# A change to a kernel

A Trainium2 kernel in Tile. Each change is traced through the code before it is run; then its result is given, and at the end why.

## The inputs

From the reference program:

~~~python
kernel_name = 'mk_seq_preln_d2_jaxref_r8_1dcbd8'
~~~

The reference program's inputs, by name, type and shape:

~~~text
L0_attn_x: float32 [8, 256, 128]
L0_attn_Wq: float32 [6, 128, 128]
L0_attn_Wk: float32 [6, 128, 128]
L0_attn_bq: float32 [6, 128]
L0_attn_bk: float32 [6, 128]
L0_attn_ln1_w: float32 [6, 128]
L0_attn_ln1_b: float32 [6, 128]
L0_attn_ln2_w: float32 [6, 128]
L0_attn_ln2_b: float32 [6, 128]
L0_attn_ln3_w: float32 [6, 128]
L0_attn_ln3_b: float32 [6, 128]
L0_attn_W1: float32 [6, 512, 128]
L0_attn_b1: float32 [6, 512]
L0_attn_W2: float32 [6, 128, 512]
L0_attn_b2: float32 [6, 128]
L0_ffn_router_DE: float32 [128, 8]
L0_ffn_w1_eDF: float32 [8, 128, 352]
L0_ffn_w3_eDF: float32 [8, 128, 352]
L0_ffn_w2_eFD: float32 [8, 352, 128]
L0_ffn_ws1_DF: float32 [128, 352]
L0_ffn_ws3_DF: float32 [128, 352]
L0_ffn_ws2_FD: float32 [352, 128]
L1_attn_ln_g: float32 [128]
L1_attn_ln_b: float32 [128]
L1_attn_in_proj_w: float32 [512, 128]
L1_attn_conv_w: float32 [256, 4]
L1_attn_conv_b: float32 [256]
L1_attn_x_proj_w: float32 [40, 256]
L1_attn_dt_proj_w: float32 [256, 8]
L1_attn_dt_proj_b: float32 [256]
L1_attn_A_log: float32 [256, 16]
L1_attn_D: float32 [256]
L1_attn_out_proj_w: float32 [128, 256]
L1_attn_res_scale: float32 []
L1_ffn_wqkv: float32 [2, 128, 1536]
L1_ffn_q_scale: float32 [2, 64]
L1_ffn_k_scale: float32 [2, 64]
L1_ffn_wo: float32 [2, 512, 128]
L1_ffn_ln_g: float32 [2, 128]
L1_ffn_ln_b: float32 [2, 128]
L1_ffn_w1: float32 [2, 128, 682]
L1_ffn_b1: float32 [2, 682]
L1_ffn_w2: float32 [2, 341, 128]
L1_ffn_b2: float32 [2, 128]
~~~

## The kernel

This version passes the check below. Parts that the changes do not touch are left out, as marked.

~~~python
from contextlib import ExitStack
import numpy as np
import concourse.bass as bass
import concourse.tile as tile
from concourse import mybir
from concourse._compat import with_exitstack
from concourse.masks import make_identity
F32 = mybir.dt.float32
BF16 = mybir.dt.bfloat16
I32 = mybir.dt.int32
AF = mybir.ActivationFunctionType
ALU = mybir.AluOpType
AX = mybir.AxisListType
PSUM = bass.MemoryType.PSUM
P = 128
NB = 8
T = 256
NC = T // P
# ... lines 19 to 26 left out
DEPTH1, HEADS1, DH1, WIN = 2, 8, 64, 64
INNER = HEADS1 * DH1
# ... lines 29 to 41 left out
def model_kernel(ctx: ExitStack, tc: tile.TileContext, A: dict, out: bass.AP):
    nc = tc.nc
    const = ctx.enter_context(tc.tile_pool(name="const", bufs=1))
    state = ctx.enter_context(tc.tile_pool(name="state", bufs=1))
    small = ctx.enter_context(tc.tile_pool(name="small", bufs=4))
# ... lines 47 to 83 left out
    wmoe = s_moe.enter_context(tc.tile_pool(name="wmoe", bufs=1, side="right"))
# ... lines 85 to 143 left out
    with ExitStack() as s0:
        wts = s0.enter_context(tc.tile_pool(name="wts", bufs=2))
        c0 = s0.enter_context(tc.tile_pool(name="c0", bufs=1))
        hp = s0.enter_context(tc.tile_pool(name="hp", bufs=2))
        wk = s0.enter_context(tc.tile_pool(name="wk", bufs=2))
        ep = s0.enter_context(tc.tile_pool(name="ep", bufs=4))
        mo = s0.enter_context(tc.tile_pool(name="mo", bufs=2))
        dgp = s0.enter_context(tc.tile_pool(name="dgp", bufs=4))
        ps_s = s0.enter_context(tc.tile_pool(name="ps_s", bufs=6, space=PSUM))
        ps_m = s0.enter_context(tc.tile_pool(name="ps_m", bufs=2, space=PSUM))
# ... lines 154 to 179 left out
        slots = {}
# ... lines 181 to 208 left out
        def plan(n, l, b):
# ... lines 210 to 213 left out
            def f_transpose():
                v["w"] = ws[l]
                v["h"] = hs[b]
                pt = ps_m.tile([P, NC, P], F32, name="pt", tag="m")
# ... lines 218 to 223 left out
            def f_qk():
                wa = v["w"][0]
                pqk = ps_m.tile([P, 2, T], F32, name="pqk", tag="m")
# ... lines 227 to 250 left out
            def s_matmul(k):
                ss = [ps_s.tile([P, 2, T], F32, name="s", tag="s") for g in range(4)]
# ... lines 253 to 286 left out
            def mix(c, part):
                if part == 0:
                    v["pacc", c] = ps_m.tile([P, T], F32, name="pacc", tag="m")
# ... lines 290 to 313 left out
            def r_transpose():
                pnw = ps_m.tile([P, NC, T], F32, name="pnw", tag="m")
# ... lines 316 to 325 left out
            def r_mix():
                psa = ps_m.tile([P, NC, P], F32, name="psa", tag="m")
# ... lines 328 to 354 left out
            def r_transpose2():
                pt = ps_m.tile([P, NC, P], F32, name="pt2", tag="m")
# ... lines 357 to 365 left out
            def r_ff1(half):
                if half == 0:
                    v["r"] = wk.tile([P, 4, T], F32, name="r", tag="r")
                pf = ps_m.tile([P, 2, T], F32, name="pf", tag="m")
# ... lines 370 to 381 left out
            def r_ff2():
                po = ps_m.tile([P, NC, P], F32, name="po", tag="m")
# ... lines 384 to 442 left out
        def sm(shape, name, bufs=2, dtype=F32):
            return mo.tile(shape, dtype, name=name, tag=name, bufs=bufs)
        def bank():
            return ps_s.tile([P, 2, T], F32, name="pe", tag="s").rearrange("p a t -> p (a t)")
        def small_bank():
            return ps_m.tile([P, 2, T], F32, name="pk", tag="m").rearrange("p a t -> p (a t)")
# ... lines 449 to 516 left out
                nc.vector.tensor_copy(v["at"], pl)
# ... lines 518 to 647 left out
                nc.tensor.matmul(v["py"], w2[:fn, NE, k, :], v["m", k][:fn], start=(k == 0), stop=(k == 2))
# ... lines 649 to 694 left out
    wlate = ctx.enter_context(tc.tile_pool(name="wlate", bufs=1))
# ... lines 696 to 708 left out
    qks = late("qks", [P, DEPTH1 * 2 * DH1], A["qks"].partition_broadcast(P))
    rot = late("rot", [P, 2, NC, 2, DH1], A["rot"])
# ... lines 711 to 713 left out
    with ExitStack() as s2:
        c2 = s2.enter_context(tc.tile_pool(name="c2", bufs=1))
        wk = s2.enter_context(tc.tile_pool(name="swk", bufs=2))
        ps_d = s2.enter_context(tc.tile_pool(name="ps_d", bufs=1, space=PSUM))
        ps_u = s2.enter_context(tc.tile_pool(name="ps_u", bufs=2, space=PSUM))
        ps_y = s2.enter_context(tc.tile_pool(name="ps_ym", bufs=1, space=PSUM))
        ps_m = s2.enter_context(tc.tile_pool(name="ps_mm", bufs=1, space=PSUM))
# ... lines 721 to 730 left out
        slots = {}
        def at(slot, order, fn):
            slots.setdefault(slot, []).append((order, len(slots[slot]) if slot in slots else 0, fn))
        def state_space(p, t0):
# ... lines 735 to 737 left out
            def bank():
                if p == 0:
                    return ps_u.tile([P, 2, T2], F32, name="pm", tag="u")[:, 0, :]
                return ps_m.tile([P, T2], F32, name="pm", tag="m")
# ... lines 742 to 888 left out
            def scan(n):
                da = das[(NU * p + n) % len(das)].rearrange("p h k t -> p (h k t)")
                pu = v["pu", n]
                nc.vector.tensor_tensor(pu, pu, v["bc", 0].unsqueeze(1).to_broadcast([P, 2, T2]), ALU.mult)
                h = wk.tile([P, 2, T2], F32, name="h", tag="h", bufs=3)
                nc.vector.tensor_tensor_scan(
                    h.rearrange("p h t -> p (h t)"), da, pu.rearrange("p h t -> p (h t)"), 0.0, ALU.mult, ALU.add
                )
                v["h", n] = h
            def weigh(n):
                hc = wk.tile([P, 2, T2], F32, name="hc", tag="hc", bufs=4)
                nc.gpsimd.tensor_tensor(hc, v["h", n], v["bc", 1].unsqueeze(1).to_broadcast([P, 2, T2]), ALU.mult)
                v["hc", n] = hc
            def skip(f):
                v["py", f] = ps_y.tile([P, T2], F32, name="py", tag="y")
                nc.tensor.matmul(v["py", f], dgd[:, f, :], v["xc"][:, f, :], start=True, stop=False)
            def sums(n):
                for k in range(4):
                    f, g, j = where(n + k // 2, k % 2)
                    nc.tensor.matmul(
                        v["py", f][32 * g : 32 * g + 32, :], ysel[:, j, :], v["hc", n + k // 2][:, k % 2, :],
                        start=False, stop=(j == 3),
                    )
            def gated(f):
                if f == 0:
                    v["y"] = wk.tile([P, 2, T2], F32, name="y", tag="y")
                nc.vector.tensor_tensor(v["y"][:, f, :], v["py", f], v["zs"][:, f, :], ALU.mult)
            def project():
                v["pp"] = bank()
                for c in range(4):
                    for f in range(2):
                        nc.tensor.matmul(
                            v["pp"][:, c * P : (c + 1) * P], v["y"][:, f, c * P : (c + 1) * P], outp[:, f, :],
                            start=(f == 0), stop=(f == 1),
                        )
            def residual():
                pp = v["pp"].rearrange("p (k n d) -> p k n d", k=2, n=NC)
                for k in range(2):
                    x = xs[2 * p + k]
                    nc.vector.scalar_tensor_tensor(x, pp[:, k], resc, x, ALU.mult, ALU.add)
            steps_ = [
                (-28, 6, collect), (-25, 5, pick), (-24, 5, stats), (-23, 5, scale), (-23, 6, again),
                (-22, 5, scale_again), (-22, 6, norm), (-21, 4, turn), (-20, 5, turned), (-20, 6, keep, 0), (-19, 6, keep, 1),
                (-9, 4, steps, 0), (-8, 5, parts, 0), (-8, 6, steps, 1), (-7, 5, parts, 1), (-7, 6, decay),
                (-7, 6, rows, 0), (-6, 4, rows_out, 0), (-6, 6, rows, 1), (-5, 4, rows_out, 1),
                (-6, 5, square, 0), (-6, 6, square, 1), (-6, 6, factor, 0), (-5, 5, square, 2), (-5, 6, factor, 1),
                (-5, 6, square, 3), (-4, 5, factor, 2), (-4, 6, factor, 3), (-4, 7, sum_), (-3, 4, times),
                (2, 2, skip, 0), (NU // 2 + 2, 6, skip, 1),
                (NU // 2 + 2, 4, gated, 0), (NU + 2, 4, gated, 1), (NU + 3, 3, project), (NU + 4, 4, residual),
            ]
            if p == 0:
                steps_ += [
                    (-19, 4, conv, 0), (-19, 5, silu, "pc", 0), (-18, 4, conv, 1), (-18, 5, silu, "pc", 1),
                    (-17, 4, gates, 0), (-17, 5, silu, "pz", 0), (-17, 6, gates, 1), (-17, 7, silu, "pz", 1), (-16, 4, exp_table),
                ]
            else:
                steps_ += [
                    (-19, 4, conv, 0), (-18, 5, raw, "pc", 0), (-17, 4, conv, 1), (-16, 5, raw, "pc", 1),
                    (-15, 4, gates, 0), (-14, 5, raw, "pz", 0), (-12, 6, gates, 1), (-11, 5, raw, "pz", 1),
                    (-10, 5, silu, "pc", 0), (-10, 5, silu, "pc", 1), (-10, 5, silu, "pz", 0), (-10, 5, silu, "pz", 1),
                    (-10, 5, exp_table),
                ]
            for n in range(NU):
                steps_ += [
                    (n - 2, 0, spread_dt, n, 0), (n - 1, 0, spread_u, n, 0),
                    (n - 2, 1, spread_dt, n, 1), (n - 1, 1, spread_u, n, 1),
                    (n - 2, 2, decays, n), (n, 2, scan, n), (n, 3, weigh, n),
                ]
                if n % 2 == 1:
                    steps_.append((n + 2, 3, sums, n - 1))
            for slot, order, fn, *args in steps_:
                at(t0 + slot, order, lambda fn=fn, args=args: fn(*args))
        for p in range(NB // 2):
            state_space(p, NU * p)
        for k, (t, src) in enumerate(late_loads):
            at(4 + k, 9, lambda t=t, src=src: nc.sync.dma_start(t, src))
        with tc.manual_schedule():
            for slot in sorted(slots):
                for _, _, fn in sorted(slots[slot], key=lambda x: x[:2]):
                    fn()
    with ExitStack() as s3:
        c3 = s3.enter_context(tc.tile_pool(name="c3", bufs=1))
        wk = s3.enter_context(tc.tile_pool(name="lwk", bufs=2))
        ps_s = s3.enter_context(tc.tile_pool(name="ps_sl", bufs=3, space=PSUM))
        ps_m = s3.enter_context(tc.tile_pool(name="ps_ml", bufs=5, space=PSUM))
        tabs = []
        lift = c3.tile([P, 1], F32, name="lift", tag="lift")
        nc.vector.memset(lift, 10.0 * LN2)
        H2 = DH1 // 2
        HF = P // 2
        qk4 = qks.rearrange("p (l a d) -> p l a d", l=DEPTH1, a=2)
        for l in range(DEPTH1):
            tb = c3.tile([P, 2, NC, 2, DH1], F32, name=f"tab{l}", tag=f"tab{l}")
            for c in range(NC):
                nc.vector.tensor_tensor(tb[:, 0, c], rot[:, 0, c], qk4[:, l], ALU.mult)
                nc.vector.tensor_tensor(tb[:, 1, c, :, 0:H2], rot[:, 1, c, :, 0:H2], qk4[:, l, :, H2:], ALU.mult)
                nc.vector.tensor_tensor(tb[:, 1, c, :, H2:], rot[:, 1, c, :, H2:], qk4[:, l, :, 0:H2], ALU.mult)
            tabs.append(tb)
        maskb = c3.tile([P, NC, 4, P], BF16, name="maskb", tag="maskb")
        nc.vector.tensor_copy(maskb, mask1.unsqueeze(2).to_broadcast([P, NC, 4, P]))
        identb = c3.tile([P, P], BF16, name="identb", tag="identb")
        nc.vector.tensor_copy(identb, ident)
        ys = []
        for b in range(NB):
            y = c3.tile([P, T + 1], F32, name=f"y{b}", tag=f"y{b}")
            nc.gpsimd.memset(y[HF:P, 0:1], 0.0)
            ys.append(y)
        SLOTS = 16
        slots = {}
        def at(slot, order, fn):
            slots.setdefault(slot, []).append((order, len(slots[slot]) if slot in slots else 0, fn))
        def mean_var(src, key):
            st = small.tile([P, NC, 6], F32, name="st", tag=f"lst{key}", bufs=2)
            mv = small.tile([P, NC, 2], F32, name="mv", tag=f"lmv{key}", bufs=2)
            for i in range(NC):
                nc.vector.bn_stats(st[:, i, :], src[:, i, :])
            for i in range(NC):
                nc.vector.bn_aggr(mv[:, i, :], st[:, i, :])
            return mv
        def inv_std(mv, key):
            rs = small.tile([P, NC], F32, name="rs", tag=f"lrs{key}", bufs=2)
            rsqrt(rs, mv[:, :, 1])
            return rs
        def normal(dst, src, mv, rs):
            for i in range(NC):
                nc.vector.tensor_scalar(
                    dst[:, i, :], src[:, i, :], mv[:, i, 0:1], rs[:, i : i + 1], ALU.subtract, ALU.mult
                )
        def transposed(src):
            pt = ps_m.tile([P, NC, P], F32, name="ptn", tag="m")
            for i in range(NC):
                nc.tensor.transpose(pt[:, i, :], src[:, i, :], ident)
            return pt
        def enter(b, t0):
            v = {}
            def stats():
                v["mv"] = mean_var(xs[b], 0)
            def scale():
                v["rs"] = inv_std(v["mv"], 0)
            def norm():
                v["y"] = wk.tile([P, NC, P], F32, name="yin", tag="yin")
                normal(v["y"], xs[b], v["mv"], v["rs"])
            def turn():
                v["pt"] = transposed(v["y"]).rearrange("p n t -> p (n t)")
            def store():
                nc.vector.tensor_copy(ys[b][0:HF, 0:T], v["pt"][0:HF, :])
                nc.vector.tensor_copy(ys[b][HF:P, 1 : T + 1], v["pt"][HF:P, :])
            for slot, order, fn in ((-6, 5, stats), (-5, 5, scale), (-4, 5, norm), (-3, 4, turn), (-2, 5, store)):
                at(t0 + slot, order, fn)
        def attention(l, b, t0):
            v = {}
            tb = tabs[l]
            yb = ys[b]
            def project(key, i, col):
                pq = ps_m.tile([P, INNER], F32, name="pq", tag="m")
                nc.tensor.matmul(
                    pq, yb[:, col : col + P], wqkv[:, l, i * INNER : (i + 1) * INNER], start=True, stop=True
                )
                v["p", key] = pq
            def value(key):
                vt = wk.tile([P, INNER], F32, name="v", tag=f"v{key}")
                if key == 1:
                    nc.gpsimd.tensor_copy(vt[0:HF, :], v["v", 0][HF:P, :])
                    nc.gpsimd.tensor_copy(vt[HF:P, :], v["v", 2][0:HF, :])
                else:
                    nc.scalar.copy(vt, v["p", key])
                v["v", key] = vt
            def square(c, i):
                sq = wk.tile([P, HEADS1, DH1], F32, name="sq", tag="sq")
                nc.scalar.activation(sq.rearrange("p h d -> p (h d)"), v["p", (c, i)], AF.Square)
                v["sq", c, i] = sq
            def rotate(c, i):
                pq = v["p", (c, i)].rearrange("p (h d) -> p h d", h=HEADS1)
                r1 = wk.tile([P, HEADS1, DH1], F32, name="r1", tag="r1", bufs=3)
                r2 = wk.tile([P, HEADS1, DH1], F32, name="r2", tag="r2", bufs=3)
                shf, shh = [P, HEADS1, DH1], [P, HEADS1, H2]
                nc.vector.tensor_tensor(r1, pq, tb[:, 0, c, i].unsqueeze(1).to_broadcast(shf), ALU.mult)
                nc.vector.tensor_tensor(
                    r2[:, :, 0:H2], pq[:, :, H2:], tb[:, 1, c, i, 0:H2].unsqueeze(1).to_broadcast(shh), ALU.mult
                )
                nc.vector.tensor_tensor(
                    r2[:, :, H2:], pq[:, :, 0:H2], tb[:, 1, c, i, H2:].unsqueeze(1).to_broadcast(shh), ALU.mult
                )
                v["r", c, i] = (r1, r2)
            def norms(c, i):
                if i == 1:
                    v["rn", c] = small.tile([P, 2, HEADS1], F32, name="rn", tag="rn", bufs=6)
                nc.vector.tensor_reduce(v["rn", c][:, i, :], v["sq", c, i], AX.X, ALU.add)
            def inverse(c):
                rn = v["rn", c]
                nc.vector.tensor_scalar(rn, rn, 1e-24, None, ALU.max)
                nc.scalar.activation(rn, rn, AF.Ln, scale=2.0**20)
                nc.scalar.activation(rn, rn, AF.Exp, scale=-0.5, bias=lift)
            def add(c, i):
                r1, r2 = v["r", c, i]
                nc.gpsimd.tensor_tensor(r1, r1, r2, ALU.add)
            def unit_keys(c):
                r1 = v["r", c, 1][0]
                nc.gpsimd.tensor_tensor(
                    r1, r1, v["rn", c][:, 1, :].unsqueeze(2).to_broadcast([P, HEADS1, DH1]), ALU.mult
                )
            def turn(c, i):
                flat = v["r", c, i][0].rearrange("p h d -> p (h d)")
                pt = ps_m.tile([P, 4, P], F32, name="ptq", tag="m")
                for k in range(4):
                    nc.tensor.transpose(pt[:, k, :], flat[:, k * P : (k + 1) * P], ident)
                v["pt", c, i] = pt
            def turned(c, i):
                if "qkt" not in v:
                    v["qkt"] = wk.tile([P, 2, 4, T], F32, name="qkt", tag="qkt")
                nc.scalar.copy(v["qkt"][:, i, :, c * P : (c + 1) * P], v["pt", c, i])
            def scores(c):
                ss = [ps_s.tile([P, 4, P], F32, name="sl", tag="s") for _ in range(2)]
                for s in ss:
                    nc.tensor.matmul(
                        s.rearrange("p j t -> p (j t)"), identb, maskb[:, c].rearrange("p j t -> p (j t)"),
                        start=True, stop=False,
                    )
                blocks = [(0, P, 0)] if c == 0 else [(0, HF, HF), (HF, HF, P)]
                for j in range(4):
                    for q0, nq, k0 in blocks:
                        for par in range(2):
                            rows = slice(HF * par, HF * par + HF)
                            nc.tensor.matmul(
                                ss[par][q0 : q0 + nq, j, :],
                                v["qkt"][rows, 0, j, c * P + q0 : c * P + q0 + nq],
                                v["qkt"][rows, 1, j, k0 : k0 + P],
                                start=False, stop=(j == 3),
                            )
                v["s", c] = ss
            def top(c):
                nm = small.tile([P, 2, 4], F32, name="nm", tag="nm", bufs=3)
                for par in range(2):
                    nc.vector.tensor_reduce(nm[:, par, :], v["s", c][par], AX.X, ALU.max, negate=True)
                rq = v["rn", c][:, 0, :].rearrange("p (j a) -> p a j", a=2)
                nc.vector.tensor_tensor(nm, nm, rq, ALU.mult)
                v["nm", c] = nm
            def expo(c, par):
                if par == 0:
                    v["e", c] = wk.tile([P, 2, 4, P], F32, name="el", tag="el")
                    v["rz", c] = small.tile([P, 2, 4], F32, name="rz", tag="rz", bufs=3)
                for j in range(4):
                    h = 2 * j + par
                    nc.scalar.activation(
                        v["e", c][:, par, j, :], v["s", c][par][:, j, :], AF.Exp,
                        scale=v["rn", c][:, 0, h : h + 1], bias=v["nm", c][:, par, j : j + 1],
                        accum_out=v["rz", c][:, par, j : j + 1],
                    )
            def divide(c, par):
                rz = v["rz", c][:, par, :]
                nc.vector.reciprocal(rz, rz)
                e = v["e", c][:, par]
                nc.gpsimd.tensor_tensor(e, e, rz.unsqueeze(2).to_broadcast([P, 4, P]), ALU.mult)
            def turn_e(c, par):
                pt = ps_m.tile([P, 4, P], F32, name="pte", tag="m")
                for j in range(4):
                    nc.tensor.transpose(pt[:, j, :], v["e", c][:, par, j, :], ident)
                v["pe", c, par] = pt
            def turned_e(c, par):
                if ("et", c) not in v:
                    v["et", c] = wk.tile([P, 2, 4, P], F32, name="et", tag="et")
                if par == 0:
                    nc.vector.tensor_copy(v["et", c][:, par], v["pe", c, par])
                else:
                    nc.scalar.copy(v["et", c][:, par], v["pe", c, par])
            def values(c):
                v["pav", c] = ps_m.tile([P, 4, P], F32, name="pav", tag="m")
                for j in range(4):
                    for q0, nq, key in [(0, P, 0)] if c == 0 else [(0, HF, 1), (HF, HF, 2)]:
                        for par in range(2):
                            hd = (2 * j + par) * DH1
                            nc.tensor.matmul(
                                v["pav", c][HF * par : HF * par + HF, j, q0 : q0 + nq],
                                v["v", key][:, hd : hd + DH1], v["et", c][:, par, j, q0 : q0 + nq],
                                start=True, stop=True,
                            )
            def valued(c):
                if c == 0:
                    v["ot"] = wk.tile([P, 4, T], F32, name="ot", tag="ot")
                    nc.scalar.copy(v["ot"][:, :, 0:P], v["pav", c])
                else:
                    nc.vector.tensor_copy(v["ot"][:, :, P:], v["pav", c])
            def out_proj():
                pn = ps_m.tile([P, T], F32, name="pn", tag="m")
                for k in range(4):
                    nc.tensor.matmul(pn, wo[:, l, k, :], v["ot"][:, k, :], start=(k == 0), stop=(k == 3))
                v["pn"] = pn
            def residual():
                for p0, off in ((0, 0), (HF, 1)):
                    y = yb[p0 : p0 + HF, off : off + T]
                    nc.vector.tensor_tensor(y, y, v["pn"][p0 : p0 + HF, :], ALU.add)
            for slot, order, fn, *args in (
                (0, 3, project, (0, 1), 1, 0), (1, 4, square, 0, 1), (1, 4, rotate, 0, 1), (2, 5, norms, 0, 1), (2, 6, add, 0, 1),
                (1, 3, project, (0, 0), 0, 0), (2, 4, square, 0, 0), (2, 4, rotate, 0, 0), (3, 5, norms, 0, 0), (3, 6, add, 0, 0),
                (4, 5, inverse, 0), (5, 6, unit_keys, 0),
                (2, 3, project, 0, 2, 0), (3, 4, value, 0),
                (3, 3, project, (1, 1), 1, P), (4, 4, square, 1, 1), (4, 4, rotate, 1, 1), (5, 5, norms, 1, 1), (5, 5, add, 1, 1),
                (4, 3, project, (1, 0), 0, P), (5, 4, square, 1, 0), (5, 4, rotate, 1, 0), (6, 5, norms, 1, 0), (6, 6, add, 1, 0),
                (7, 5, inverse, 1), (8, 6, unit_keys, 1),
                (6, 3, project, 2, 2, P), (7, 4, value, 2), (8, 6, value, 1),
                (5, 5, turn, 0, 0), (6, 5, turned, 0, 0), (7, 5, turn, 0, 1), (8, 3, turned, 0, 1),
                (8, 5, turn, 1, 0), (9, 4, turned, 1, 0), (10, 4, turn, 1, 1), (11, 4, turned, 1, 1),
                (9, 3, scores, 0), (10, 2, top, 0), (11, 3, expo, 0, 0), (12, 3, expo, 0, 1),
                (12, 3, scores, 1), (13, 2, top, 1), (14, 3, expo, 1, 0), (15, 3, expo, 1, 1),
                (12, 2, divide, 0, 0), (13, 3, divide, 0, 1), (13, 4, turn_e, 0, 0), (14, 4, turn_e, 0, 1),
                (14, 4, turned_e, 0, 0), (15, 2, turned_e, 0, 1), (16, 3, values, 0), (17, 3, valued, 0),
                (15, 2, divide, 1, 0), (16, 3, divide, 1, 1), (16, 4, turn_e, 1, 0), (17, 4, turn_e, 1, 1),
                (17, 3, turned_e, 1, 0), (18, 2, turned_e, 1, 1), (19, 3, values, 1), (20, 3, valued, 1),
                (21, 4, out_proj), (22, 4, residual),
            ):
                at(t0 + slot, order, lambda fn=fn, args=args: fn(*args))
        def feed_forward(l, b0, t0):
            v = {}
            def turn_in(k):
                y = ys[b0 + k][:, 0:T].rearrange("p (n t) -> p n t", n=NC)
                v["pt", k] = transposed(y)
            def stats(k):
                v["mv", k] = mean_var(v["pt", k], 1)
            def scale(k):
                v["rs", k] = inv_std(v["mv", k], 1)
            def norm(k):
                v["hk", k] = wk.tile([P, NC, P], F32, name="hk", tag="hk")
                normal(v["hk", k], v["pt", k], v["mv", k], v["rs", k])
            def turn_back(k):
                v["pb", k] = transposed(v["hk", k])
            def store(k):
                if k == 0:
                    v["hnt"] = wk.tile([P, 2 * T], F32, name="hnt", tag="hnt")
                nc.vector.tensor_scalar(
                    v["hnt"][:, k * T : (k + 1) * T], v["pb", k].rearrange("p n t -> p (n t)"),
                    colf[:, l, 6:7], colf[:, l, 7:8], ALU.mult, ALU.add,
                )
            def up(which, k):
                f0, fn = HCH[k]
                pg = ps_m.tile([P, 2 * T], F32, name=which, tag="m")
                w0 = f0 + (HID if which == "pg" else 0)
                nc.tensor.matmul(pg[:fn], wg1[:, l, w0 : w0 + fn], v["hnt"], start=True, stop=True)
                v[which, k] = pg
            def gelu():
                v["g"] = wk.tile([P, 3, 2 * T], F32, name="g", tag="g")
                for k, (f0, fn) in enumerate(HCH):
                    nc.scalar.activation(
                        v["g"][:fn, k, :], v["pg", k][:fn], AF.Gelu, bias=colf[:fn, l, 3 + k : 4 + k]
                    )
                nc.scalar.preload_act_table_set("natural_log_exp_and_others")
            def times(k):
                fn = HCH[k][1]
                nc.vector.scalar_tensor_tensor(
                    v["g"][:fn, k, :], v["pa", k][:fn], colf[:fn, l, k : k + 1], v["g"][:fn, k, :], ALU.add, ALU.mult
                )
            def down():
                pf = ps_m.tile([P, 2 * T], F32, name="pff", tag="m")
                for k, (f0, fn) in enumerate(HCH):
                    nc.tensor.matmul(pf, wg2[:fn, l, k, :], v["g"][:fn, k, :], start=(k == 0), stop=(k == 2))
                v["pf"] = pf
            def residual():
                for k in range(2):
                    y = ys[b0 + k]
                    if l == DEPTH1 - 1:
                        v["out", k] = wk.tile([P, NC, P], F32, name="yo", tag="yo")
                    for p0, off in ((0, 0), (HF, 1)):
                        ps = slice(p0, p0 + HF)
                        src = y[ps, off : off + T]
                        dst = src if l < DEPTH1 - 1 else v["out", k].rearrange("p n t -> p (n t)")[ps, :]
                        nc.vector.scalar_tensor_tensor(
                            dst, v["pf"][ps, k * T : (k + 1) * T], b2c[ps, l : l + 1], src, ALU.add, ALU.add
                        )
            def leave(k):
                pt = transposed(v["out", k])
                b = b0 + k
                nc.vector.tensor_tensor(xs[b], xs[b], pt, ALU.add)
                nc.sync.dma_start(out[b].rearrange("(c p) d -> p c d", p=P), xs[b])
            for slot, order, fn, *args in (
                (10, 3, turn_in, 0), (11, 5, stats, 0), (12, 5, scale, 0), (12, 6, norm, 0), (13, 5, turn_back, 0), (14, 5, store, 0),
                (26, 3, turn_in, 1), (27, 5, stats, 1), (28, 5, scale, 1), (28, 6, norm, 1), (29, 5, turn_back, 1), (30, 5, store, 1),
                (33, 4, up, "pg", 0), (36, 4, up, "pg", 1), (38, 4, up, "pg", 2), (39, 5, gelu),
                (40, 4, up, "pa", 0), (41, 5, times, 0), (42, 4, up, "pa", 1), (43, 5, times, 1),
                (43, 4, up, "pa", 2), (44, 5, times, 2), (46, 4, down), (48, 4, residual),
            ) + (((49, 4, leave, 0), (50, 4, leave, 1)) if l == DEPTH1 - 1 else ()):
                at(t0 + slot, order, lambda fn=fn, args=args: fn(*args))
        for n in range(DEPTH1 * NB):
            l, b = n // NB, n % NB
            if l == 0:
                enter(b, SLOTS * n)
            attention(l, b, SLOTS * n)
            if b % 2 == 1:
                feed_forward(l, b - 1, SLOTS * n)
        nc.scalar.preload_act_table_set("natural_log_exp_and_others")
        with tc.manual_schedule():
            for slot in sorted(slots):
                for _, _, fn in sorted(slots[slot], key=lambda x: x[:2]):
                    fn()
def _constants():
    pos = np.arange(T)
    rel = np.exp(-np.abs(pos[:, None] - pos[None, :]).astype(np.float64) / 16.0) * HEADS0
    rel16 = rel.reshape(NC, P, T).transpose(1, 0, 2)
    kmask = (np.arange(P)[:, None] // DH0 % 4 == np.arange(4)[None, :])
    sel32 = (np.arange(P)[:, None] % 32 == np.arange(32)[None, :])
    moec = np.concatenate(
        [np.arange(NE) - NE, np.arange(NE) * TT * P, np.arange(TT) * P, np.arange(MB) * P, np.arange(MB)]
    )
    tri = np.triu(np.ones((P, P)), 1)
    row, each = np.arange(P)[:, None, None], np.arange(4)[None, :, None]
    ssel = row % 32 == 8 * each + np.arange(P)[None, None, :] // NS
    ysel = 8 * each + row // NS == np.arange(32)[None, None, :]
    half = np.arange(0, DH1, 2, dtype=np.float32)
    inv = np.float32(1.0) / np.float32(10000.0) ** (half / np.float32(DH1))
    t = pos.astype(np.float32)
    fr = (t[:, None] * inv[None, :]).astype(np.float64)
    base = (half.astype(np.float64) + 0.4 * DH1) / (1.4 * DH1)
    sc = base[None, :] ** ((t.astype(np.float64) - T // 2) / (WIN // 2))[:, None]
    rot = np.empty((2, T, 2, 2, DH1 // 2))
# ... lines 1301 to 1304 left out
    rot = rot.reshape(2, NC, P, 2, DH1).transpose(2, 0, 1, 3, 4)
    i, j = np.arange(P)[:, None], np.arange(P)[None, :]
    tiles = ((i, j), (i % WIN + WIN, j))
# ... lines 1308 to 1361 left out
~~~

## The check

Each version is built for the chip and then run in the instruction-level simulator with its race detector on. The run must end, and the outputs must be finite and agree with the reference within bounds. A version can fail by a data race, a semaphore race, a deadlock, NaN or inf, wrong values, a read of memory that it has not written, or a refusal by the build. The simulator fills memory that was never written with NaN and refuses most reads of bytes that still belong to an earlier tile. Tile gives a tile its slot at its first write; tiles of one tag take their slots in the order in which the code first writes them, while other ready work may be reordered; a deadlock over slots is found when the kernel is built. The race detector takes semaphore waits and drains, with what follows from them, as order. Queue order serves between TensorE's matmuls and transposes, except in the row-tile case below; on another engine it does not order a compute instruction's write after an earlier compute instruction's read, whatever the distance. It also counts as data races, when nothing orders them, two engines on one PSUM bank and 32-partition quadrant, reads included; two matmuls from different row tiles of one tiling mode into one bank and quadrant; and two Pool instructions in which different Q7 cores both read or both write the same 16 partitions, the cores being counted from each operand's start partition. A wait on an engine's compute instruction covers its earlier compute instructions. Most reads of SBUF or PSUM bytes last written under another tensor's name are refused, padding included.

## Change 1, to the kernel above

~~~diff
--- before.py
+++ after.py
@@ -969,8 +969,8 @@
     with ExitStack() as s3:
         c3 = s3.enter_context(tc.tile_pool(name="c3", bufs=1))
         wk = s3.enter_context(tc.tile_pool(name="lwk", bufs=2))
-        ps_s = s3.enter_context(tc.tile_pool(name="ps_sl", bufs=3, space=PSUM))
-        ps_m = s3.enter_context(tc.tile_pool(name="ps_ml", bufs=5, space=PSUM))
+        ps_s = s3.enter_context(tc.tile_pool(name="ps_sl", bufs=4, space=PSUM))
+        ps_m = s3.enter_context(tc.tile_pool(name="ps_ml", bufs=4, space=PSUM))
         tabs = []
         lift = c3.tile([P, 1], F32, name="lift", tag="lift")
         nc.vector.memset(lift, 10.0 * LN2)
~~~

### Trace

1. The diff has one hunk with two lines. `ps_s` (`ps_sl`, tag `s`) goes from 3 to 4 buffers. `ps_m` (`ps_ml`, tag `m`) goes from 5 to 4. No shape, index or instruction changes.

2. Space: every tile of both tags is at most 2 KiB per partition, one bank. 4 + 4 = 8 banks, as 3 + 5 was, and the Trainium skill's PSUM page gives eight banks. The earlier PSUM pools close with their own stacks, so space closes.

3. Tag `s`: `scores(0)` writes two tiles at slot 9 and `expo` reads them at 11 and 12; `scores(1)` writes two at (12,3), read at 13 to 15. A fourth buffer only relaxes this. Closed.

4. Tag `m` in attention, as (slot, order), slots relative to its start: k01 (0,3) to (1,4); q00 (1,3) to (2,4); v0 (2,3) to (3,4); k11 (3,3) to (4,4); q10 (4,3) to (5,4); turn 00 (5,5) to (6,5); v2 (6,3) to (7,4). The previous attention, 16 slots earlier, adds pav0 and its turn_e 1,0 at slot 0, released at (1,3); turn_e 1,1 (1,4) to (2,2); pav1 (3,3) to (4,3); `out_proj` (5,4) to (6,4).

5. `feed_forward` starts at an odd block. `up("pg",0)` at 33, `up("pg",1)` at 36 and `up("pg",2)` at 38 land at slots 1, 4 and 6 of the odd block two later, first n = 3. All stay until `gelu` at 39, slot 7 order 5.

6. First trip, n = 1: no `pg` tile is live, so the early slots hold at most about three. Block 2: the feed-forward's offsets 16 to 31 add only `turn_in` and `turn_back` from slot 10 on. These close within four.

7. Middle trip, n = 3. At (1,4): k01, q00, pg0, turn_e 1,1, four. At (3,3): v0, pg0, pav1, k11, four. At (4,4): pg0, k11, q10, pg1, four, then k11 goes. At (5,4), `out_proj` is inserted earlier than this attention's `square` and `rotate`, so q10 is still held: pg0, pg1, q10, pn, four. All fit.

8. At (5,5) comes `turn(0,0)`, `ps_m.tile([P, 4, P], F32, name="ptq", tag="m")`, a fifth request. Merely exceeding the count in code order is not fatal: in the passing code (6,4) asks for a sixth tile (pg0, pg1, pn, ptq, v2, pg2) with five buffers, since a later reader on another queue can still release one. The question is whether one of the four can be released without `turn(0,0)`.

9. q10 is read by `rotate(1,0)` on Vector, which first writes `r1 = wk.tile(..., tag="r1", bufs=3)`. The r1 tiles of this attention are k01, q00, k11 and q10, in that order. k01's r1 is last read by `turn(0,1)` at (7,5), k11's by `turn(1,1)` at (10,4), and q00's by `turn(0,0)` at (5,5), through `flat = v["r", c, i][0]`. The fourth r1 therefore needs `turn(0,0)` or a later transpose. Vector stops at `rotate(1,0)`, and q10 stays held.

10. pn is released by `residual` of the previous attention at (6,4), on Vector behind the stopped `rotate(1,0)`. The block runs under `with tc.manual_schedule():`, and Vector is a strict FIFO by the Trainium skill's PSUM page. pn stays held.

11. pg0 and pg1 are released by `gelu` at (7,5) on Scalar, also strict FIFO. Ahead of it stand `turned(0,0)` at (6,5), which reads the very transpose that waits, and `value(2)` at (7,4), whose projection comes after `turn(0,0)` on TensorE. Both stay held.

12. Thus `turn(0,0)` waits for an `m` slot held by q10, pn, pg0 or pg1. q10 and pn wait through `rotate(1,0)` for an r1 slot from `turn(0,0)`; pg0 and pg1 wait through Scalar for `turn(0,0)`. The cycle is closed. With five buffers `turn(0,0)` takes the fifth, frees q00's r1, and everything moves.

13. Remaining places: at (11,4) turn_in, pa1, ptq and pa2 make four. At (14,4) turn_e 0,1 may be a fifth, but turn_e 0,0 is released by `turned_e(0,0)` on Vector, which needs no later matmul. These close.

14. Forecast: a slot cycle in block 3 at `turn(0,0)`, found when the kernel is built. The only doubt is whether the builder may move `gelu` or `residual` ahead inside the manual schedule. No data or value fault precedes it.

Verdict before the run: it deadlocks (chance of passing: 5 in 100).

### Result

The version deadlocked.

~~~text
DeadlockException: Deadlock detected!
Tile r1_17105 (needed by I-17107, InstTensorTensor from kernel.py::1065) is waiting for a slot of tag 'r1' (without tag= or offset=, a tile's tag is its name) of pool 'lwk' (bufs=3); all of that tag's slots are held by r1_17042, r1_17052, r1_17090.
Tile ptq_17113 (needed by I-17114, InstMatmult from kernel.py::1094) is waiting for a slot of tag 'm' of pool 'ps_ml' (bufs=4); all of that tag's slots are held by pg_17033, pg_17086, pn_17098, pq_17084.
If the tiles on a line above must be live at the same time, raise bufs= for their tag or give some of them another tag.
  line 1358, in kernel: with tile.TileContext(nc) as tc:
~~~

## Trying a fix

Steps 8 to 12 found it: `r1_17105` lacks one of three `r1` slots, and `ptq_17113` one of the four `m` slots held by `pg_17033`, `pg_17086`, `pn_17098` and `pq_17084`. Moving `pn` to tag `s`, idle then, removes one `m` holder and keeps both buffer counts.

~~~diff
--- before.py
+++ after.py
@@ -1170,5 +1170,5 @@
                     nc.vector.tensor_copy(v["ot"][:, :, P:], v["pav", c])
             def out_proj():
-                pn = ps_m.tile([P, T], F32, name="pn", tag="m")
+                pn = ps_s.tile([P, T], F32, name="pn", tag="s")
                 for k in range(4):
                     nc.tensor.matmul(pn, wo[:, l, k, :], v["ot"][:, k, :], start=(k == 0), stop=(k == 3))
~~~

At (5,5) pg0, pg1 and q10 leave the fourth `m` slot to `turn(0,0)`, which frees q00's `r1`. At (6,4) `pg2` is a fifth request, but `turned(0,0)` on Scalar releases `ptq` without it; (14,4) closes through `turned_e(0,0)`. `pn` lives from (5,4) to (6,4), after the last `expo` and before `scores(0)` at slot 9. Banks stay at eight. The remaining risk is a miscounted `m` peak. Chance of passing: 92 in 100.

The patched version passed the check.

The run confirms that the build no longer meets the slot cycle and that the outputs pass; the patched version was not run on a chip. The patch cures the fault, and keeps the four-slot tag `s` and the four-slot tag `m`. One of the four `s` slots now also serves `pn`. A fourth `r1` buffer is another place, not run; whether SBUF has room for it is not printed.

## Why change 1 failed

The deciding rule is in the check's text: a tile gets its slot at its first write, and a cycle of waits over slots is found when the kernel is built. A request beyond the count is harmless only if some holder's release needs nothing behind that request. Before the change the fifth `m` slot protected `turn(0,0)`, with `r1` at `bufs=3` as now.

On a chip. The build stops while the instructions are being ordered, so no program exists and nothing reaches a chip.

The trace in hindsight. Steps 7 to 12 decided it and hold: the count of live `m` tiles and the `r1` edge. The first result settles the doubt left in step 14: neither `gelu` nor `residual` was moved ahead. Step 10 rested on the wording `with tc.manual_schedule():`, whose builder code is not printed; the result agrees with it. The patched version passed with the `m` count unchanged, so one holder fewer was enough, and no second fault showed.

To carry over. When a tag loses slots, count the tiles held at each request, and count a tile as held while a reader of it still waits for a slot of another tag, as q10 is here at `turn(0,0)` although its readers stand earlier in the code. For a request beyond the count, follow the holders' releases through their engines' order and through the other tags they need; one release that needs nothing behind the request is enough.
